# A change to a kernel

A Trainium2 kernel in raw Bass. Each change is traced through the code before it is run; then its result is given, and at the end why.

## The inputs

From the reference program:

~~~python
kernel_name = 'mk_gnn_resnorm_d4_gnn_r16_5ee241'
~~~

The reference program's inputs, by name, type and shape:

~~~text
x: float32 [6250, 16]
src: int32 [200000]
dst: int32 [200000]
edge_attr_16: float32 [200000, 16]
edge_attr_8: float32 [200000, 8]
edge_type_8: int32 [200000]
node_vec1: float32 [6250, 1]
L0_gnn_W_msg: float32 [16, 256]
L0_gnn_b_msg: float32 [256]
L0_gnn_W_attn: float32 [16, 256]
L0_gnn_b_attn: float32 [256]
L1_gnn_W1: float32 [8, 16, 16]
L1_gnn_root1: float32 [16, 16]
L1_gnn_b1: float32 [16]
L1_gnn_W2: float32 [8, 16, 16]
L1_gnn_root2: float32 [16, 16]
L1_gnn_b2: float32 [16]
L2_gnn_W_msg_tp: float32 [16, 8, 16]
L2_gnn_W_msg_lin: float32 [16, 16]
L2_gnn_W_upd_tp: float32 [16, 16, 16]
L2_gnn_W_upd_lin: float32 [16, 16]
L3_gnn_edge_w: float32 [3, 8, 256]
L3_gnn_edge_b: float32 [3, 256]
L3_gnn_root_w: float32 [3, 16, 16]
L3_gnn_root_b: float32 [3, 16]
L3_gnn_bn_gamma: float32 [2, 16]
L3_gnn_bn_beta: float32 [2, 16]
L3_gnn_pred_w: float32 [16, 16]
L3_gnn_pred_b: float32 [16]
~~~

## The kernel

This version passes the check below. Parts that the changes do not touch are left out, as marked.

~~~python
from contextlib import ExitStack
import concourse.bass as bass
from concourse import mybir
F32 = mybir.dt.float32
I32 = mybir.dt.int32
I16 = mybir.dt.int16
BF16 = mybir.dt.bfloat16
F32R = mybir.dt.float32r
ALU = mybir.AluOpType
ACT = mybir.ActivationFunctionType
X = mybir.AxisListType.X
N, D = 6250, 16
EDGES, E = 200000, 200704
NP, NJ, JT = 6272, 56, 49
CH, T = 128, 1568
# ... lines 16 to 18 left out
TB0, NB0 = 8, 196
# ... lines 20 to 30 left out
TWO = range(2)
# ... lines 32 to 45 left out
    def at(self, n):
        return self.sem, n + self.base
# ... lines 48 to 56 left out
    def on(self, d):
        return Blk(self.i, self.k + d, self.n, self.tb, self.u)
    def count(self, per, more):
        return self.i * (self.u * per) + (self.k * per + more)
# ... lines 61 to 64 left out
def due(count):
    return not isinstance(count, int) or count > 0
# ... lines 67 to 87 left out
def program(nc, io, out):
    ctx = ExitStack()
    with ctx:
# ... lines 91 to 99 left out
        def dram(name, shape, dt=F32):
            return nc.dram_tensor(name, shape, dt, kind="Internal").ap()
        V, S, PE, PO, SP = nc.vector, nc.scalar, nc.tensor, nc.gpsimd, nc.sync
        table8 = dram("node_table8", (NP, 8 * D))
        table9 = dram("node_table9", (NP, 9 * D))
        sums = dram("running_sums", (E + 8, D))
# ... lines 106 to 122 left out
        before = sb("chain_mask", [CH, CH])
# ... lines 124 to 146 left out
        PS = ctx.enter_context(nc.psum_tensor("PS", [128, 8, 512], F32))
# ... lines 148 to 176 left out
        dst_c = io["dst"].rearrange("(p t) -> p t", p=CH)
        ea8_c = io["edge_attr_8"].rearrange("(p t) f -> p t f", p=CH)
        src_c = io["src"].rearrange("(p t) -> p t", p=CH)
        dst_blocks = io["dst"].rearrange("(b t) -> b t", t=32)
# ... lines 181 to 189 left out
        def setup_sync():
# ... lines 191 to 196 left out
            SP.dma_start(xn[:, 0:48, :], io["x"][0:6144, :].rearrange("(j p) f -> p j f", p=128)).then_inc(*x_in.up(16))
            SP.dma_start(xn[0:N - 6144, 48, :], io["x"][6144:N, :]).then_inc(*x_in.up(16))
# ... lines 199 to 362 left out
        def pair(name):
            return [sem(f"{name}{k}") for k in TWO]
        def four(name):
            return [sem(f"{name}{k}") for k in range(U0)]
        waug = sb("waug", [128, 2 * C2], F32, L)
        idx = [sb(f"idx{k}", [CH, TB0], I32, L) for k in range(U0)]
        flb = [sb(f"flb{k}", [CH, TB0, 3], F32, L) for k in range(U0)]
        h = [sb(f"h{k}", [CH, TB0, D], F32, L) for k in range(U0)]
        efT = [sb(f"efT{k}", [128, 2, CH], F32, L) for k in range(U0)]
        M = [sb(f"M{k}", [CH, TB0, C2], F32, L) for k in TWO]
        ST = [sb(f"ST{k}", [CH, 2, TB0, C2], F32, L) for k in range(U0)]
        minus = sb("minus_ident", [128, 128], F32, L)
        e2 = sb("e2", [CH, TB0, C2], F32, L)
        PX = [sb(f"PX{k}", [CH, 2, TB0, C2], F32, L) for k in range(U0)]
        wa = PS[0:CH, 0:2, :].rearrange("p b (t c) -> p (b t) c", c=C2)
        wm = PS[0:CH, 2:4, :].rearrange("p b (t c) -> p (b t) c", c=C2)
        below = PS[0:CH, 4:8, :].rearrange("p b (t c) -> p (b t) c", c=C2)
        cf = [sb(f"cf{k}", [CH, C2], F32, L) for k in TWO]
        SEARCH_PER, SEARCH_TAIL, SEARCH_VECTOR_TAIL = 2, 16, 8
        SEARCH_2 = U0 * (SEARCH_TAIL - SEARCH_VECTOR_TAIL) + 2
        found = ExitStack()
        g2 = sb("lasts_got", [128, JT, LASTS], I32, found)
        g3 = g2[:, :, :].rearrange("p j c -> p (j c)")[:, 0:JT * 32].rearrange("p (j c) -> p j c", c=32)
        def search_pool(js):
            if js[0] == 0:
                PO.wait_ge(*full_up.next())
                PO.nop(nofuse=True)
            for j in js:
                PO.indirect_dma_start(g2[:, j, :], None, io["dst_lasts"],
                                      bass.IndirectOffsetOnAxis(ap=at_i[0][:, j:j + 1], axis=0)).then_inc(*lasts_in.up(16))
        def search_pool_2(js):
            if js[0] == 0:
                PO.wait_ge(*block_up.next())
                PO.nop(nofuse=True)
            for j in js:
                PO.indirect_dma_start(g3[:, j, :], None, dst_blocks,
                                      bass.IndirectOffsetOnAxis(ap=at_i[1][:, j:j + 1], axis=0)).then_inc(*block_in.up(16))
        def search_vector():
            at_most = g2[:, :, :].bitcast(F32)
            V.wait_ge(*lasts_in.next(16 * JT))
            V.tensor_tensor(at_most, g2[:, :, :], bc(nid[:, :], LASTS, 2), ALU.is_le).then_inc(*vd.up())
            V.wait_ge(*vd.now())
            V.tensor_reduce(at_f[:, :], at_most, X, ALU.add).then_inc(*vd.up())
            V.wait_ge(*vd.now())
            V.scalar_tensor_tensor(out=at_f[:, :], in0=full[:, :], scalar=float(LASTS), in1=at_f[:, :],
                                   op0=ALU.mult, op1=ALU.add).then_inc(*vd.up())
            V.wait_ge(*vd.now())
            V.tensor_scalar(at_f[:, :], at_f[:, :], float(E // 32 - 1), None, ALU.min).then_inc(*vd.up())
            V.wait_ge(*vd.now())
            V.tensor_copy(at_i[1][:, :], at_f[:, :]).then_inc(*block_up.up())
        def count_in_blocks():
            at_most = g3.bitcast(F32)
            V.wait_ge(*block_in.next(16 * JT))
            V.tensor_tensor(at_most, g3, bc(nid[:, :], 32, 2), ALU.is_le).then_inc(*vd.up())
            V.wait_ge(*vd.now())
            V.tensor_reduce(has[:, :], at_most, X, ALU.add).then_inc(*vd.up())
            V.wait_ge(*vd.now())
            V.scalar_tensor_tensor(out=upto[:, 1:], in0=at_f[:, :], scalar=32.0, in1=has[:, :],
                                   op0=ALU.mult, op1=ALU.add).then_inc(*v2t.up())
        def search_vector_2():
            V.wait_ge(*t2v.next())
            V.tensor_tensor(has[:, :], upto[:, 1:], PS[:, 0, 0:JT], ALU.is_gt).then_inc(*vd.up())
            V.tensor_scalar(at_f[:, :], upto[:, 1:], -1.0 - E, None, ALU.add).then_inc(*vd.up())
            V.tensor_scalar(begin_f[:, :], PS[:, 0, 0:JT], -float(SKIP), None, ALU.add).then_inc(*vd.up())
            V.tensor_copy(first_idx[:, :], first_of[:, :]).then_inc(*vd.up())
            V.wait_ge(*vd.now())
            V.tensor_tensor(at_f[:, :], at_f[:, :], has[:, :], ALU.mult).then_inc(*vd.up())
            V.tensor_tensor(begin_f[:, :], begin_f[:, :], has[:, :], ALU.mult).then_inc(*vd.up())
            V.wait_ge(*vd.now())
            V.tensor_scalar(begin_idx[:, :], begin_f[:, :], float(SKIP), None, ALU.add).then_inc(*vd.up())
            V.tensor_scalar(end_idx[:, 0:JT], at_f[:, :], float(E), None, ALU.add).then_inc(*vd.up())
            V.wait_ge(*vd.now())
        def search_tensor():
            PE.wait_ge(*v2t.next())
            PE.matmul(PS[:, 0, 0:JT], down[0][:, :], upto[:, 1:], start=True, stop=False)
            PE.matmul(PS[:, 0, 0:JT], down[1][:, :], upto[:, 0:JT], start=False, stop=True).then_inc(*t2v.up())
        l_clear, w_in = signal("l0_cleared"), signal("l0_weights")
        l_ix = four("l_ix")
        l_in, l_fl, l_g, l_st, l_ms = four("l_in"), four("l_fl"), four("l_g"), four("l_st"), four("l_ms")
        l_wa, l_wm, l_e2, l_fw, l_bw, l_a = sem("l_wa"), sem("l_wm"), sem("l_e2"), sem("l_fw"), sem("l_bw"), sem("l_a")
# ... lines 443 to 450 stand in the diff
        m_rows_c = m_rows.rearrange("(p t) c -> p t c", p=CH)
        def l0_first_vector():
            V.tensor_scalar(minus[:, :], ident[:, :], -1.0, None, ALU.mult).then_inc(*l_clear.up())
            V.memset(waug[:, :], 0.0).then_inc(*l_clear.up())
            V.memset(M[1][:, TB0 - 1, :], 0.0).then_inc(*l_clear.up())
            V.memset(ST[U0 - 1][:, :, TB0 - 1, :], 0.0).then_inc(*l_clear.up())
            V.wait_ge(*l_clear.now())
        def l0_first_sync():
            SP.wait_ge(*l_clear.next(4))
            for q in range(4):
                for o, w, b in ((0, "L0_gnn_W_attn", "L0_gnn_b_attn"), (C2, "L0_gnn_W_msg", "L0_gnn_b_msg")):
                    SP.dma_start(waug[32 * q:32 * q + D, o:o + C2], io[w]).then_inc(*w_in.up(16))
                    SP.dma_start(waug[32 * q + D:32 * q + D + 1, o:o + C2], io[b].rearrange("(a n) -> a n", a=1))\
                        .then_inc(*w_in.up(16))
            SP.wait_ge(*w_in.now())
        def l0_sync():
            def load_sources(b):
                if due(n := b.slot(16 * TB0, 0)):
                    SP.wait_ge(l_g[b.k], n)
                    SP.nop(nofuse=True)
                SP.dma_start(idx[b.k][:, :], src_c[:, b.cols()]).then_inc(l_ix[b.k], 16)
            def load_in(b):
                if due(n := b.on(-U0).count(2, 2)):
                    SP.wait_ge(l_wm, n)
                    SP.nop(nofuse=True)
                SP.dma_start(efT[b.k][:, :, :], io["edge_attr_16_t"][:, bass.ds(b.i * (2 * U0) + 2 * b.k, 2), :])\
                    .then_inc(l_in[b.k], 16)
            def load_fl(b):
                if due(n := b.on(-U0).count(TB0, TB0)):
                    SP.wait_ge(l_s, n)
                    SP.nop(nofuse=True)
                SP.dma_start(flb[b.k][:, :, :], flags[:, b.cols(), :]).then_inc(l_fl[b.k], 16)
            def store_sums(b):
                SP.wait_ge(l_s, b.count(TB0, TB0))
                SP.nop(nofuse=True)
                for c in TWO:
                    SP.dma_start(s_rows_c[c][:, b.cols(), :], ST[b.k][:, c, :, :]).then_inc(l_st[b.k], 16)
            def store_maxima(b):
                SP.wait_ge(l_bw, b.count(TB0 - 1, TB0 - 1))
                SP.nop(nofuse=True)
                SP.dma_start(m_rows_c[:, b.cols(), :], M[b.k % 2][:, :, :]).then_inc(l_ms[b.k], 16)
            def first(b):
                for k in range(3):
                    load_sources(b.on(k))
                load_in(b)
                load_fl(b)
                load_in(b.on(1))
            def body(b):
                if b.on(3).exists():
                    load_sources(b.on(3))
                if b.on(2).exists():
                    load_in(b.on(2))
                if b.on(1).exists():
                    load_fl(b.on(1))
                if b.on(-1).exists():
                    store_maxima(b.on(-1))
                if b.on(-2).exists():
                    store_sums(b.on(-2))
            def last(b):
                store_maxima(b)
                store_sums(b.on(-1))
                store_sums(b)
            loop(SP, body, NB0, TB0, first=first, last=last, u=U0)
            for k in range(U0):
                SP.wait_ge(l_st[k], 32 * NB0 // U0)
                SP.wait_ge(l_ms[k], 16 * NB0 // U0)
        def l0_pool():
            def gather(b):
                PO.wait_ge(l_ix[b.k], b.slot(16, 16))
                if due(n := b.on(-U0).count(1, 1)):
                    PO.wait_ge(l_t, n)
                    PO.nop(nofuse=True)
# ... lines 523 to 529 stand in the diff
                    n = U0 * b.i + b.k - (NB0 - U0 * SEARCH_TAIL)
                    if n < SEARCH_2 and SEARCH_PER * n < JT:
                        search_pool(range(SEARCH_PER * n, min(SEARCH_PER * n + SEARCH_PER, JT)))
                    m = n - SEARCH_2
                    if m >= 0 and SEARCH_PER * m < JT:
                        search_pool_2(range(SEARCH_PER * m, min(SEARCH_PER * m + SEARCH_PER, JT)))
            loop(PO, gather, NB0, TB0, u=U0, tail=SEARCH_TAIL)
        def l0_tensor():
            def weigh(b, half, message):
                if message:
                    if due(m := b.count(2, half)):
# ... lines 541 to 581 stand in the diff
                for n in (3, 2, 1, 0):
                    less_maxima(b, n)
                search_tensor()
                weigh(b.on(-1), 1, 1)
                weigh(b, 0, 1)
                weigh(b, 1, 1)
            loop(PE, body, NB0, TB0, first=first, last=last, u=U0)
        def l0_scalar():
            def exp_half(b, half):
                S.wait_ge(l_le, b.count(2, 2 - half))
                if due(n := b.on(-U0).count(TB0, TB0)):
                    S.wait_ge(l_s, n)
# ... lines 594 to 604 stand in the diff
                act.then_inc(l_x, 1)
            loop(S, body, NB0, TB0, u=U0)
# ... lines 607 to 615 stand in the diff
            def forward(b, q):
# ... lines 617 to 630 stand in the diff
                if due(k := b.count(TB0 - 1, n)):
                    V.wait_ge(l_bw, k)
                V.scalar_tensor_tensor(out=m[:, q, :], in0=m[:, q + 1, :], scalar=flb[b.k][:, q, 2:3],
                                       in1=m[:, q, :], op0=ALU.add, op1=ALU.max).then_inc(l_bw, 1)
            def factor(b):
                V.wait_ge(l_bw, b.count(TB0 - 1, TB0 - 1))
                if due(n := b.on(-2).count(1, 1)):
                    V.wait_ge(l_q, n)
                V.scalar_tensor_tensor(out=cf[b.k % 2][:, :], in0=M[1 - b.k % 2][:, TB0 - 1, :],
                                       scalar=flb[b.k][:, 0, 0:1], in1=M[b.k % 2][:, 0, :],
                                       op0=ALU.add, op1=ALU.subtract).then_inc(l_a, 1)
            def exp_by_source(b):
                P = PX[b.k]
                V.wait_ge(l_ex, b.count(3, 3))
                if due(n := b.on(-U0).count(TB0, TB0)):
                    V.wait_ge(l_s, n)
                V.tensor_tensor(P[:, 1, 0:OWN, :].rearrange("p t (i o) -> p t i o", i=D),
                                P[:, 0, 0:OWN, :].rearrange("p t (i o) -> p t i o", i=D),
                                bc(h[b.k][:, 0:OWN, :], D, 3), ALU.mult).then_inc(l_t, 1)
            def carried(b):
                if due(n := b.slot(32, 0)):
                    V.wait_ge(l_st[b.k], n)
                V.wait_ge(l_ex, b.count(3, 3))
                if due(n := b.count(TB0, 0)):
                    V.wait_ge(l_s, n)
                V.tensor_tensor(ST[b.k][:, :, 0, :], ST[(b.k - 1) % U0][:, :, TB0 - 1, :],
                                bc(cf[b.k % 2][:, :], 2, 1), ALU.mult).then_inc(l_q, 1)
            def messages(b, half):
                ts = slice(4 * half, 4 * half + 4)
                P = PX[b.k]
                V.wait_ge(l_t, b.count(1, 1))
                if half:
                    V.wait_ge(l_x, b.count(1, 1))
                V.wait_ge(l_wm, b.count(2, half + 1))
# ... lines 665 to 678 stand in the diff
                if a:
                    backward(a, 0)
                if c:
# ... lines 682 to 699 stand in the diff
                    sum_step(c, 0)
                if a:
                    backward(a, 6)
                forward(b, 0)
                if a:
                    factor(a)
                if c:
# ... lines 707 to 717 stand in the diff
                    count_in_blocks()
            def last(b):
                backward(b, 0)
                carried(b.on(-1))
                backward(b, 1)
                exp_by_source(b.on(-1))
                for n in range(2, TB0 - 1):
                    backward(b, n)
                factor(b)
                for c in (b.on(-1), b):
# ... lines 728 to 739 stand in the diff
        l0_first_sync()
        nc.all_engine_barrier()
        l0_sync()
        l0_pool()
        l0_tensor()
        l0_scalar()
        l0_vector()
        nc.all_engine_barrier()
        found.close()
        end = TB0 - 1
        last_m, last_s = M[1][:, end, :], ST[U0 - 1][:, :, end, :]
        mT = [sb(f"mT{k}", [128, 3, CH + 1], F32, L) for k in TWO]
        w1 = sb("w1", [128, CH], F32, L)
        w2 = sb("w2", [128, CH], F32, L)
        rsc = sb("rsc", [128, CH], F32, L)
        inT = sb("inT", [128, 3, CH], F32, L)
        px = PX[0][:, :, :, :].rearrange("p a t c -> p (a t c)")
        carry, got, mt = px[:, 0:3 * C2], px[:, 3 * C2:6 * C2], px[:, 6 * C2:7 * C2]
        ea = px[:, 7 * C2:9 * C2].rearrange("p (a c) -> p a c", a=2)
        q_got, q_new, q_put = signal("rows_got"), signal("rows_merged"), signal("rows_put")
        def two_of(ap):
            return ap.rearrange("p (a c) -> p a c", a=2)
        def chain_tensor():
            for k in TWO:
                for c in range(3):
                    of = last_s[:, c - 1, 128 * k:128 * k + 128] if c else last_m[:, 128 * k:128 * k + 128]
                    PE.transpose(PS[:, c, 0:CH], of, ident[0:CH, 0:CH]).then_inc(*t2v.up())
                PE.wait_ge(*v2t.next(3))
                for c in range(3):
                    PE.transpose(PS[0:CH, 4 + c, 0:128], mT[k][:, c, 0:CH], ident[:, :]).then_inc(*t2v.up())
        def chain_scalar():
            for k in TWO:
                S.wait_ge(*v2s.next(2))
                S.activation(w1[:, :], w1[:, :], ACT.Exp).then_inc(*s2v.up())
                S.activation(w2[:, :], w2[:, :], ACT.Exp).then_inc(*s2v.up())
            S.wait_ge(*v2s.next(2))
            S.activation(ea[:, :, :], ea[:, :, :], ACT.Exp).then_inc(*s2v.up())
        def chain_pool():
            PO.indirect_dma_start(got[:, 0:C2], None, m_rows,
                                  bass.IndirectOffsetOnAxis(ap=patch_sum_src[:, 0:1], axis=0)).then_inc(*q_got.up(16))
            for c in TWO:
                PO.indirect_dma_start(got[:, C2 + c * C2:2 * C2 + c * C2], None, s_rows[c],
                                      bass.IndirectOffsetOnAxis(ap=patch_sum_src[:, 0:1], axis=0)).then_inc(*q_got.up(16))
            PO.wait_ge(*q_new.next())
            PO.nop(nofuse=True)
            for c in TWO:
                PO.indirect_dma_start(s_rows[c], bass.IndirectOffsetOnAxis(ap=patch_sum[:, 0:1], axis=0),
                                      got[:, C2 + c * C2:2 * C2 + c * C2], None, bounds_check=lim_s, oob_is_err=False)\
                    .then_inc(*q_put.up(16))
            PO.wait_ge(*q_put.now())
        def chain_vector():
            V.tensor_scalar(rsc[:, :], cc_row[:, :], BIG, -BIG, ALU.mult, ALU.add).then_inc(*vd.up())
            for k in TWO:
                V.memset(mT[k][:, :, :], 0.0).then_inc(*vd.up())
            for k in TWO:
                V.wait_ge(*t2v.next(3))
                V.wait_ge(*vd.now())
                V.tensor_copy(inT[:, :, :], PS[:, 0:3, 0:CH]).then_inc(*v2t.up())
                V.wait_ge(*v2t.now())
                V.tensor_tensor_scan(mT[k][:, 0, 1:], rsc[:, :], inT[:, 0, :], 0.0, ALU.add, ALU.max).then_inc(*vd.up())
                V.wait_ge(*vd.now())
                V.tensor_tensor(w1[:, :], inT[:, 0, :], mT[k][:, 0, 1:], ALU.subtract).then_inc(*v2s.up())
                V.tensor_tensor(w2[:, :], mT[k][:, 0, 0:CH], rsc[:, :], ALU.add).then_inc(*vd.up())
                V.wait_ge(*vd.now())
                V.tensor_tensor(w2[:, :], w2[:, :], mT[k][:, 0, 1:], ALU.subtract).then_inc(*v2s.up())
                V.wait_ge(*s2v.next(2))
                V.tensor_tensor(inT[:, 1:3, :], inT[:, 1:3, :], bc(w1[:, :], 2, 1), ALU.mult).then_inc(*vd.up())
                V.wait_ge(*vd.now())
                for c in (1, 2):
                    V.tensor_tensor_scan(mT[k][:, c, 1:], w2[:, :], inT[:, c, :], 0.0, ALU.mult, ALU.add)\
                        .then_inc(*v2t.up())
                V.wait_ge(*t2v.next(3))
                V.tensor_copy(carry[:, :].rearrange("p (c h n) -> p c h n", c=3, h=2)[:, :, k, :],
                              PS[0:CH, 4:7, 0:128]).then_inc(*vd.up())
            V.wait_ge(*vd.now())
            V.wait_ge(*q_got.next(48))
            V.tensor_tensor(mt[:, :], got[:, 0:C2], carry[:, 0:C2], ALU.max).then_inc(*vd.up())
            V.wait_ge(*vd.now())
            V.tensor_tensor(ea[:, 0, :], got[:, 0:C2], mt[:, :], ALU.subtract).then_inc(*v2s.up())
            V.tensor_tensor(ea[:, 1, :], carry[:, 0:C2], mt[:, :], ALU.subtract).then_inc(*v2s.up())
# ... lines 820 to 835 left out
        def rows_pool():
            for k in range(7):
                for j in range(7):
                    for c in TWO:
                        PO.indirect_dma_start(rb[k][:, j, c * C2:c * C2 + C2], None, s_rows[c],
# ... lines 841 to 905 left out
        def times_tensor(more=False):
            PE.wait_ge(*bd_up.next())
            PE.wait_ge(*xT_up.next())
            for k in range(7):
                mm = PE.matmul(PS[:, 2 + k // 4, 128 * (k % 4):128 * (k % 4) + 128],
                               xT[:, 128 * k:128 * k + 128], blockdiag[:, :, :].rearrange("p g o -> p (g o)"), start=(not more or k % 4 == 0), stop=not more)
            mm.then_inc(*prod_up.up())
        def carried_tensor():
            for g in range(NPG):
                PE.wait_ge(*node_up.next())
                for j in range(4 * g, min(4 * g + 4, JT)):
                    mm = PE.matmul(prod_ps[:, D * j:D * j + D], node_of[g % 3][:, 128 * (j % 4):128 * (j % 4) + 128], carried[:, :],
                                   start=False, stop=(j in (31, JT - 1)))
                mm.then_inc(*node_used.up())
# ... lines 920 to 955 left out
        more = sb("more", [CH, 2, 8], F32, L)
# ... lines 957 to 966 left out
        def coef_sync():
            SP.dma_start(tyi[:, :], io["edge_type_8"].rearrange("(p t) -> p t", p=CH)).then_inc(*ty_in.up(16))
# ... lines 969 to 993 left out
        def coef_vector():
# ... lines 995 to 1013 left out
            for k, (row, of) in enumerate(((fr, last_of), (fr, first_of), (lr, last_of), (lr, first_of))):
                V.tensor_scalar(q_[k][:, :], row[:, :], of[:, 0:1], None, ALU.is_equal).then_inc(*vd.up())
# ... lines 1016 to 1156 left out
        def expand_tensor(R, x, wide):
# ... lines 1158 to 1160 left out
            for k in range(7):
# ... lines 1162 to 1164 left out
                for q in range(4):
                    mm = PE.matmul(PS[:, at + q, 0:2 * R * D], xT[:, 128 * k:128 * k + 128],
                                   wide[:, 2 * q:2 * q + 2, :].rearrange("p s n -> p (s n)"))
                mm.then_inc(*tab_ps.up())
# ... lines 1169 to 1195 left out
        def conv(no, name, edge, weights, always=None):
            L, early, expanding = ExitStack(), ExitStack(), ExitStack()
            both = always is not None
            R = 9 if both else 8
# ... lines 1200 to 1205 left out
            yr, yg, run, turned, kp, hot_ = [], [], [], [], [], []
# ... lines 1207 to 1217 left out
            def buffers():
                for k in TWO:
# ... lines 1220 to 1223 left out
                    turned.append(sb(f"{name}turned{k}", [CH, TBC, D], F32, L))
# ... lines 1225 to 1228 left out
            LAG = 2 if both else 1
# ... lines 1230 to 1240 left out
            def rows(b, half, from_):
                return from_[some(b, NG + 16 * half, 16), :].rearrange("(a t) c -> a (t c)", a=1).to_broadcast([128, 2048])
            def load_low(b, half):
                if not make:
                    return
                if due(n := b.on(-1).count(4 * KT, 2 * KT * half + 2 * KT)):
                    SP.wait_ge(*h_oh.at(n))
                    SP.nop(nofuse=True)
                SP.dma_start(rb2[half][:, :], rows(b, half, pick_b)).then_inc(h_rb[half].sem, 16)
            def load_high(b, half):
                if due(n := groups(b.on(-1), 4 * half + 4)):
                    SP.wait_ge(*h_mk.at(n))
                    SP.nop(nofuse=True)
                for h in TWO:
                    of = pick_a[h, some(b, NG + 16 * half, 16), :].rearrange("(a t) c -> a (t c)", a=1)
                    SP.dma_start(ra[half][64 * h:64 * h + 64, :], of.to_broadcast([64, 2048])).then_inc(h_ra[half].sem, 16)
# ... lines 1257 to 1269 left out
            def conv_sync():
                def store_sums(b):
                    SP.wait_ge(*c_tp.at(b.count(1, 1)))
                    SP.nop(nofuse=True)
                    SP.dma_start(sums_c[:, b.cols(), :], turned[b.k][:, :, :]).then_inc(c_st[b.k].sem, 16)
                def first(b):
                    for half in TWO:
                        load_low(b.on(1), half)
                        load_high(b.on(1), half)
# ... lines 1279 to 1293 left out
            def conv_pool():
                def gather(b):
# ... lines 1296 to 1300 left out
                    for q in range(NG):
# ... lines 1302 to 1307 left out
                        PO.indirect_dma_start(to, None, table, bass.IndirectOffsetOnAxis(ap=ix[b.k][:, q:q + 1], axis=0))\
                            .then_inc(c_g[b.k].sem, 16)
                loop(PO, gather, **LOOP)
            def conv_tensor():
                def pick_rows(b, q, m0, m1):
# ... lines 1313 to 1316 left out
                    for m in range(m0, m1):
# ... lines 1318 to 1321 left out
                        mm = PE.matmul(PS[:, 4 + q % 2, :], parts[:, n % 2, n // 2, :],
                                       hot_[q % 2][:, n // 2, :], start=(m == 0), stop=(m == PICKS - 1))
                    if m0 < m1 == PICKS:
                        mm.then_inc(h_g.sem, 1)
                def weigh_rows(b, q):
# ... lines 1327 to 1329 left out
                    for r in range(4):
                        mm = PE.matmul(weighed(q)[:, r, 0:R * D], mx[q % (1 + LAG)][:, 128 * r:128 * r + 128],
                                       every[:, 0:R, :].rearrange("p r o -> p (r o)"))
                    mm.then_inc(h_sel.sem, 1)
# ... lines 1334 to 1364 left out
            def conv_scalar():
# ... lines 1366 to 1384 left out
                def turn(b):
# ... lines 1386 to 1388 left out
                    S.activation(turned[b.k][:, :, :], run[b.k][:, :, :].rearrange("p f t -> p t f"), ACT.Copy)\
# ... lines 1390 to 1587 left out
            def ends_pool():
                for j in range(JT):
                    PO.indirect_dma_start(agg[:, j, :], None, sums,
                                          bass.IndirectOffsetOnAxis(ap=end_idx[:, j:j + 1], axis=0)).then_inc(s_agg, 16)
            def prepare():
# ... lines 1593 to 1596 left out
                for half in TWO:
                    load_low(b, half)
                    load_high(b, half)
# ... lines 1600 to 1651 left out
        def begin_pool():
            PO.wait_ge(*x_done.now())
            PO.nop(nofuse=True)
            for j in range(JT):
                PO.indirect_dma_start(x_first, bass.IndirectOffsetOnAxis(ap=begin_idx[:, j:j + 1], axis=0), xn[:, j, :], None,
# ... lines 1657 to 1659 left out
            PO.indirect_dma_start(chunk_x[:, :], None, x_rows, bass.IndirectOffsetOnAxis(ap=first_idx[:, 0:1], axis=0))\
                .then_inc(*x_put.up(16))
            PO.wait_ge(*x_put.now())
        def conv_by_source(wide):
            L = ExitStack()
            G, HT, HX = TB // 4, TB // 2, TB // 4
            GX = HX * D
# ... lines 1667 to 1693 left out
            dst_cols = io["dst"].rearrange("(p t) -> p t", p=CH)
# ... lines 1695 to 1742 left out
            def m_pool():
                def gather(b):
# ... lines 1745 to 1748 left out
                    for q in range(HT):
                        PO.indirect_dma_start(yg[b.k][:, q, :], None, table8,
                                              bass.IndirectOffsetOnAxis(ap=ix[b.k][:, q:q + 1], axis=0)).then_inc(m_g[b.k], 16)
                loop(PO, gather, NB, TB)
            def m_tensor():
                def turn_x(b):
# ... lines 1755 to 1757 left out
                    for h in TWO:
                        mm = PE.transpose(x_ps[:, 128 * h:128 * h + 128],
                                          xs[:, HX * h:HX * h + HX, :].rearrange("p t f -> p (t f)"), ident[:, :])
                    mm.then_inc(c_turn, 1)
                def rows_of(b, h):
# ... lines 1763 to 1766 left out
                    for t0, t1 in ((0, 4), (4, HX)):
                        mm = PE.matmul(y_ps(h)[:, t0 * 128:t1 * 128], xt[0:GX, h, :],
                                       wide[0:GX, t0:t1, :].rearrange("p t n -> p (t n)"))
                    mm.then_inc(c_y, 1)
                def spread(b, q):
                    PE.wait_ge(c_lhs, b.count(G, q + 1))
                    for two in TWO:
                        j = 2 * q + two
                        PE.wait_ge(c_wd, b.count(2 * G, j + 1))
                        for r in TWO:
                            for part in TWO:
                                for k in TWO:
                                    mm = PE.matmul(PS[:, 6 + k, 0:A7 // 2], lhs[(G * b.k + q) % 2][:, 2 * two + r, part, :],
                                                   hr[(2 * G * b.k + j) % 4][:, r, k * A7 // 2:(k + 1) * A7 // 2],
                                                   start=False, stop=False)
                        mm.then_inc(c_ag, 1)
# ... lines 1783 to 1855 left out
            def m_vector():
# ... lines 1857 to 1860 left out
                def carry_on(b):
# ... lines 1862 to 1871 left out
                    row = xr[b.k][:, :, :].rearrange("p f t -> p (f t)")
                    V.tensor_tensor_scan(row, kx[b.k][:, :, :].rearrange("p f t -> p (f t)"), row, 0.0, ALU.mult, ALU.add)\
                        .then_inc(c_fill, 1)
                def weigh(b, h):
                    if h == 0:
                        V.wait_ge(m_co[b.k], b.slot(16, 16))
                    if h < 2:
                        V.wait_ge(c_y, b.count(2, h + 1))
                        ts = slice(HT + HX * h, HT + HX * h + HX)
                        rows = y_ps(h).rearrange("p (t r o) -> p t r o", t=HX, r=8)
                    else:
                        V.wait_ge(m_g[b.k], b.slot(16 * HT, 16 * HT))
                        ts = slice(0, HT)
                        rows = yg[b.k][:, ts, :].rearrange("p t (r o) -> p t r o", r=8)
                    V.tensor_tensor(yg[b.k][:, ts, :].rearrange("p t (r o) -> p t r o", r=8), rows,
                                    bc(co[b.k][:, ts, :], D, 3), ALU.mult).then_inc(c_pr, 1)
# ... lines 1888 to 1926 left out
                def body(b):
                    pv = b.on(-1) if b.on(-1).exists() else None
                    for q in range(G):
# ... lines 1930 to 1934 left out
                        if q in (0, 1, 2):
                            weigh(b, q)
# ... lines 1937 to 2012 left out
        def log_softmax_scalar():
            S.wait_ge(*soft_up.next())
            S.activation(tn[:, :, :], hn[:, :, :], ACT.Exp).then_inc(*exp_up.up())
# ... lines 2016 to 2018 left out
        typed_convs = [conv(n, f"r{n}", coefs, io["L1_gnn_" + W].rearrange("r i o -> i r o")) for n, W in enumerate(("W1", "W2"))]
        for n, (root, bias) in enumerate((("root1", "b1"), ("root2", "b2"))):
# ... lines 2021 to 2035 left out
            times_sync(io["L1_gnn_" + root])
            row_sync(io["L1_gnn_" + bias])
# ... lines 2038 to 2052 left out
        wide2 = expand_nodes("e2", xn, io["L2_gnn_W_msg_tp"], hold)
# ... lines 2054 to 2059 left out
        def update_sync():
            SP.dma_start(wu[:, :, :], io["L2_gnn_W_upd_tp"].rearrange("(a i) h k -> (i h) a k", a=2)).then_inc(*wu_in.up(16))
            times_sync(io["L2_gnn_W_msg_lin"])
            times_sync(io["L2_gnn_W_upd_lin"])
# ... lines 2064 to 2092 left out
        def update_tensor():
            PE.wait_ge(*wu_in.next(16))
            for n in range(STEPS + 1):
                if n < STEPS:
# ... lines 2097 to 2099 left out
                    for k in range(4):
                        mm = PE.transpose(turned_ps(n)[:, 128 * k:128 * k + 128], zu[n % 4][:, 128 * k:128 * k + 128], ident[:, :])
                    mm.then_inc(*zu_turned.up())
                if n:
                    PE.wait_ge(zt_up.sem, zt_at + n)
                    for k in range(4):
                        mm = PE.matmul(PS[:, 4 + k // 2, (n - 1) * D:n * D], zuT[(n - 1) % 4][:, k, :], wu[:, k % 2, :],
                                       start=(k % 2 == 0), stop=(k % 2 == 1))
                    mm.then_inc(*zu_used.up())
# ... lines 2109 to 2152 left out
            V.wait_ge(*vd.now())
            V.nop().then_inc(*row_used.up())
            V.tensor_tensor(hn[:, :, :], hn[:, :, :], bc(mean[:, :], NJ, 1), ALU.mult).then_inc(*vd.up())
            V.wait_ge(*vd.now())
            V.wait_ge(*row_up.next(16))
            V.tensor_tensor(hn[:, :, :], hn[:, :, :], bc(row_b[:, :], NJ, 1), ALU.add).then_inc(*vd.up())
            V.wait_ge(*vd.now())
            V.nop().then_inc(*row_used.up())
        def batchnorm_tensor():
            column_mean_tensor()
            column_mean_tensor()
        def batchnorm_scalar():
            S.wait_ge(*var_up.next())
            S.activation(mean[:, :], mean[:, :], ACT.Sqrt).then_inc(*std_up.up())
        h3 = xn
        both_convs = [conv(2 + n, f"c{n}", ea8_c, io["L3_gnn_edge_w"][n, :, :].rearrange("j (i o) -> i j o", i=D),
                           io["L3_gnn_edge_b"][n, :].rearrange("(i o) -> i o", i=D)) for n in range(3)]
        for n in range(3):
            prepare, expand, whole = both_convs[n]
            if n == 0:
                prepare()
            expand(h3)
            whole()
            if n < 2:
                both_convs[n + 1][0]()
            times_sync(io["L3_gnn_root_w"][n, :, :])
            row_sync(io["L3_gnn_root_b"][n, :])
            turn_tensor(h3)
            times_tensor(more=True)
            aggregate_vector(2 + n)
            carried_tensor()
            if n < 2:
                row_sync(io["L3_gnn_bn_gamma"][n, :])
                batchnorm_vector()
                batchnorm_tensor()
                batchnorm_scalar()
                row_sync(io["L3_gnn_bn_beta"][n, :])
            relu_vector()
            h3 = hn
        done = signal("x_done")
        stored = again(pick_out)
        def predict_vector():
            turn_vector()
            times_vector()
            V.wait_ge(*row_up.next(16))
            V.tensor_tensor(hn[:, :, :], prod_ps.rearrange("p (j f) -> p j f", f=D), bc(row_b[:, :], NJ, 1), ALU.add)\
                .then_inc(*vd.up())
            layernorm_vector(xn, hn)
            V.wait_ge(*vd.now())
            V.nop().then_inc(*done.up())
        def predict_sync():
            times_sync(io["L3_gnn_pred_w"])
            row_sync(io["L3_gnn_pred_b"])
            SP.wait_ge(*done.next())
            SP.nop(nofuse=True)
            SP.dma_start(out[0:6144, :].rearrange("(j p) f -> p j f", p=128), xn[:, 0:48, :]).then_inc(*stored.up(16))
            SP.dma_start(out[6144:N, :], xn[0:N - 6144, 48, :]).then_inc(*stored.up(16))
            SP.wait_ge(*stored.now())
        predict_vector()
        predict_sync()
        turn_tensor(hn)
        times_tensor()
        layernorm_scalar()
NAMES = ['x', 'src', 'dst', 'edge_attr_16', 'edge_attr_8', 'edge_type_8',
         'L0_gnn_W_msg', 'L0_gnn_b_msg', 'L0_gnn_W_attn', 'L0_gnn_b_attn',
         'L1_gnn_W1', 'L1_gnn_root1', 'L1_gnn_b1', 'L1_gnn_W2', 'L1_gnn_root2', 'L1_gnn_b2',
         'L2_gnn_W_msg_tp', 'L2_gnn_W_msg_lin', 'L2_gnn_W_upd_tp', 'L2_gnn_W_upd_lin',
         'L3_gnn_edge_w', 'L3_gnn_edge_b', 'L3_gnn_root_w', 'L3_gnn_root_b',
         'L3_gnn_bn_gamma', 'L3_gnn_bn_beta', 'L3_gnn_pred_w', 'L3_gnn_pred_b']
def kernel(**inputs):
    import numpy as np
    import concourse.bacc as bacc
    from concourse.bass_utils import run_bass_kernel_spmd
    nc = bacc.Bacc("TRN2", target_bir_lowering=False, num_devices=1)
    arrays, io = {}, {}
    filler = {"src": 0, "dst": N, "edge_attr_16": 0, "edge_attr_8": 0, "edge_type_8": 0}
    for name in NAMES:
        arr = np.asarray(inputs[name])
        if name in filler:
            rest = np.full((E - EDGES,) + arr.shape[1:], filler[name], arr.dtype)
            arr = np.concatenate([arr, rest])
        if name == "edge_attr_16":
            turned = np.zeros((T // 4, 4, 32, CH), arr.dtype)
            turned[:, :, 0:D, :] = arr.reshape(CH, T // 4, 4, D).transpose(1, 2, 3, 0)
            turned[:, :, D, :] = 1
            name, arr = "edge_attr_16_t", turned.reshape(T // 4, 128, CH).transpose(1, 0, 2)
        arr = np.ascontiguousarray(arr)
        if name == "dst":
            lasts = np.ascontiguousarray(arr[31::32].reshape(CH, LASTS))
            arrays["in_dst_lasts"] = lasts
            io["dst_lasts"] = nc.dram_tensor("in_dst_lasts", lasts.shape, mybir.dt.from_np(lasts.dtype), kind="ExternalInput").ap()
        arrays["in_" + name] = arr
        io[name] = nc.dram_tensor("in_" + name, arr.shape, mybir.dt.from_np(arr.dtype), kind="ExternalInput").ap()
    out = nc.dram_tensor("out", (N, D), F32, kind="ExternalOutput").ap()
    program(nc, io, out)
    r = run_bass_kernel_spmd(nc, [arrays], core_ids=[0])
    return r.results[0]["out"]
~~~

## The check

Each version is built for the chip and then run in the instruction-level simulator with its race detector on. The run must end, and the outputs must be finite and agree with the reference within bounds. A version can fail by a data race, a semaphore race, a deadlock, NaN or inf, wrong values, a read of memory that it has not written, or a refusal by the build. The simulator fills memory that was never written with NaN and refuses most reads of bytes that still belong to an earlier tile.

## Change 1, to the kernel above

~~~diff
--- before.py
+++ after.py
@@ -443,8 +443,6 @@
         l_le = sem("l_le")
         l_x = sem("l_x")
         OWN = 4
-        def at(q):
-            return 2 * (q % 4) + q // 4
         l_ex, l_t, l_p, l_q, l_s = sem("l_ex"), sem("l_t"), sem("l_p"), sem("l_q"), sem("l_s")
         lim_s = PO.to_reg(E - 1)
         s_rows_c = [r[0:E, :].rearrange("(p t) c -> p t c", p=CH) for r in s_rows]
@@ -523,7 +521,7 @@
                     PO.wait_ge(l_x, n)
                 PO.nop(nofuse=True)
                 for q in range(TB0):
-                    PO.indirect_dma_start(h[b.k][:, at(q), :], None, io["x"],
+                    PO.indirect_dma_start(h[b.k][:, q, :], None, io["x"],
                                           bass.IndirectOffsetOnAxis(ap=idx[b.k][:, q:q + 1], axis=0))\
                         .then_inc(l_g[b.k], 16)
                 if isinstance(b.i, int) and b.i > 0:
@@ -541,41 +539,41 @@
                         PE.wait_ge(l_p, m)
                 else:
                     PE.wait_ge(l_in[b.k], b.slot(16, 16))
-                    if due(m := b.count(2, 1 - half)):
+                    if due(m := b.count(2, half)):
                         PE.wait_ge(l_e2, m)
-                for q in (2 * half, 2 * half + 1, 2 * half + 4, 2 * half + 5):
+                for q in range(4 * half, 4 * half + 4):
                     row = 32 * (q % 4)
-                    mm = PE.matmul((wm if message else wa)[:, at(q) - 4 * half, :], efT[b.k][row:row + D + 1, q // 4, :],
+                    mm = PE.matmul((wm if message else wa)[:, q - 4 * half, :], efT[b.k][row:row + D + 1, q // 4, :],
                                    waug[row:row + D + 1, C2 * message:C2 * message + C2])
                 mm.then_inc(l_wm if message else l_wa, 1)
             def put_back(b, n):
-                PE.wait_ge(l_e2, b.count(2, 2 - n // 2))
+                PE.wait_ge(l_e2, b.count(2, 1 + n // 2))
                 if due(m := b.on(-1).count(3, 2 - n // 2)):
                     PE.wait_ge(l_ex, m)
                 PE.matmul(PS[0:CH, 4 + n, :], ident[:, :], e2[:, 2 * n:2 * n + 2, :], start=True, stop=False)
             def less_maxima(b, n):
-                PE.wait_ge(l_bw, b.count(TB0 - 1, TB0 - 1 - n))
-                mm = PE.matmul(PS[0:CH, 4 + n, :], minus[:, :], M[b.k % 2][:, n::4, :], start=False, stop=True)
+                PE.wait_ge(l_bw, b.count(TB0 - 1, TB0 - 1 - 2 * n))
+                mm = PE.matmul(PS[0:CH, 4 + n, :], minus[:, :], M[b.k % 2][:, 2 * n:2 * n + 2, :], start=False, stop=True)
                 if n % 2 == 0:
                     mm.then_inc(l_le, 1)
             def first(b):
-                weigh(b, 1, 0)
+                weigh(b, 0, 0)
             def body(b):
                 a = b.on(-1) if b.on(-1).exists() else None
                 c = b.on(-2) if b.on(-2).exists() else None
-                weigh(b, 0, 0)
                 if a:
                     less_maxima(a, 3)
-                if c:
-                    weigh(c, 1, 1)
+                weigh(b, 1, 0)
                 if a:
                     less_maxima(a, 2)
                     less_maxima(a, 1)
                     less_maxima(a, 0)
-                for n in (3, 2, 1, 0):
+                if c:
+                    weigh(c, 1, 1)
+                for n in range(4):
                     put_back(b, n)
                 if b.on(1).exists():
-                    weigh(b.on(1), 1, 0)
+                    weigh(b.on(1), 0, 0)
                 if a:
                     weigh(a, 0, 1)
             def last(b):
@@ -594,11 +592,13 @@
                 S.activation(PX[b.k][:, 0, 4 * half:4 * half + 4, :], below[:, 4 * half:4 * half + 4, :], ACT.Exp).then_inc(l_ex, 1)
             def body(b):
                 exp_half(b, 1)
-                exp_half(b, 0)
-                S.wait_ge(l_a, b.count(1, 1))
-                S.activation(cf[b.k % 2][:, :], cf[b.k % 2][:, :], ACT.Exp).then_inc(l_ex, 1)
-                S.wait_ge(l_ex, b.count(3, 3))
                 for t in range(OWN, TB0):
+                    if t == OWN:
+                        S.wait_ge(l_ex, b.count(3, 1))
+                    if t == OWN + 1:
+                        exp_half(b, 0)
+                        S.wait_ge(l_a, b.count(1, 1))
+                        S.activation(cf[b.k % 2][:, :], cf[b.k % 2][:, :], ACT.Exp).then_inc(l_ex, 1)
                     for i in range(D):
                         act = S.activation(PX[b.k][:, 1, t, D * i:D * i + D], PX[b.k][:, 0, t, D * i:D * i + D], ACT.Copy,
                                            scale=h[b.k][:, t, i:i + 1])
@@ -607,9 +607,9 @@
         def l0_vector():
             def logits(b, half):
                 ts = slice(4 * half, 4 * half + 4)
-                if half == 1:
+                if half == 0:
                     V.wait_ge(l_g[b.k], b.slot(16 * TB0, 16 * TB0))
-                V.wait_ge(l_wa, b.count(2, 2 - half))
+                V.wait_ge(l_wa, b.count(2, 1 + half))
                 V.tensor_tensor(e2[:, ts, :].rearrange("p t (i o) -> p t i o", i=D),
                                 wa[:, :, :].rearrange("p t (i o) -> p t i o", i=D),
                                 bc(h[b.k][:, ts, :], D, 3), ALU.mult).then_inc(l_e2, 1)
@@ -617,14 +617,16 @@
                 m = M[b.k % 2]
                 if q == 0:
                     V.wait_ge(l_fl[b.k], b.slot(16, 16))
-                    V.wait_ge(l_e2, b.count(2, 2))
+                    V.wait_ge(l_e2, b.count(2, 1))
                     if due(n := (b2 := b.on(-2)).slot(16, 16)):
                         V.wait_ge(l_ms[b2.k], n)
+                if q == 4:
+                    V.wait_ge(l_e2, b.count(2, 2))
                 if due(n := b.count(TB0, q)):
                     V.wait_ge(l_fw, n)
                 prev = m[:, q - 1, :] if q else M[1 - b.k % 2][:, TB0 - 1, :]
                 V.scalar_tensor_tensor(out=m[:, q, :], in0=prev, scalar=flb[b.k][:, q, 0:1],
-                                       in1=e2[:, at(q), :], op0=ALU.add, op1=ALU.max).then_inc(l_fw, 1)
+                                       in1=e2[:, q, :], op0=ALU.add, op1=ALU.max).then_inc(l_fw, 1)
             def backward(b, n):
                 q, m = TB0 - 2 - n, M[b.k % 2]
                 V.wait_ge(l_fw, b.count(TB0, TB0))
@@ -665,14 +667,14 @@
                 V.tensor_tensor(P[:, 1, ts, :], wm[:, :, :], P[:, 1, ts, :], ALU.mult).then_inc(l_p, 1)
             def sum_step(b, q):
                 s, P = ST[b.k], PX[b.k]
-                V.wait_ge(l_p, b.count(2, 1 if q < 2 else 2))
+                V.wait_ge(l_p, b.count(2, q // 4 + 1))
                 if q == 0:
                     V.wait_ge(l_q, b.count(1, 1))
-                    V.tensor_tensor(s[:, :, 0, :], s[:, :, 0, :], P[:, :, at(0), :], ALU.add).then_inc(l_s, 1)
+                    V.tensor_tensor(s[:, :, 0, :], s[:, :, 0, :], P[:, :, 0, :], ALU.add).then_inc(l_s, 1)
                 else:
                     V.wait_ge(l_s, b.count(TB0, q))
                     V.scalar_tensor_tensor(out=s[:, :, q, :], in0=s[:, :, q - 1, :], scalar=flb[b.k][:, q, 1:2],
-                                           in1=P[:, :, at(q), :], op0=ALU.mult, op1=ALU.add).then_inc(l_s, 1)
+                                           in1=P[:, :, q, :], op0=ALU.mult, op1=ALU.add).then_inc(l_s, 1)
             def body(b):
                 a = b.on(-1) if b.on(-1).exists() else None
                 c = b.on(-2) if b.on(-2).exists() else None
@@ -682,18 +684,16 @@
                     carried(c)
                 if a:
                     backward(a, 1)
-                logits(b, 1)
+                logits(b, 0)
                 if a:
                     backward(a, 2)
                 if c:
                     exp_by_source(c)
                 if a:
                     backward(a, 3)
+                    backward(a, 4)
                 if c:
                     messages(c, 0)
-                if a:
-                    backward(a, 4)
-                logits(b, 0)
                 if a:
                     backward(a, 5)
                 if c:
@@ -707,11 +707,21 @@
                     sum_step(c, 1)
                 forward(b, 1)
                 if c:
+                    sum_step(c, 2)
+                forward(b, 2)
+                logits(b, 1)
+                forward(b, 3)
+                if c:
+                    sum_step(c, 3)
+                forward(b, 4)
+                if c:
                     messages(c, 1)
-                for q in range(2, TB0):
+                for q in range(5, TB0):
                     forward(b, q)
                     if c:
-                        sum_step(c, q)
+                        sum_step(c, q - 1)
+                if c:
+                    sum_step(c, TB0 - 1)
                 if isinstance(b.i, int) and b.i == NB0 // U0 - SEARCH_VECTOR_TAIL and b.k == 0:
                     search_vector()
                 if isinstance(b.i, int) and b.i == NB0 // U0 - 1 and b.k == U0 - 1:
@@ -728,12 +738,10 @@
                     if c.k == b.k:
                         exp_by_source(c)
                         carried(c)
-                    messages(c, 0)
-                    sum_step(c, 0)
-                    sum_step(c, 1)
-                    messages(c, 1)
-                    for q in range(2, TB0):
-                        sum_step(c, q)
+                    for half in TWO:
+                        messages(c, half)
+                        for q in range(4 * half, 4 * half + 4):
+                            sum_step(c, q)
             loop(V, body, NB0, TB0, last=last, u=U0, head=2, tail=SEARCH_VECTOR_TAIL)
             search_vector_2()
         l0_first_vector()
~~~

### Trace

1. Hunks in order.
- H1 removes `at(q)`, which mapped q = 0..7 to slots 0,2,4,6,1,3,5,7.
- H2: the gather writes `h[b.k][:, q, :]`.
- H3, PE: `weigh` takes q = 4·half..4·half+3 into `wa`/`wm` slot `q - 4*half`, with a new `l_e2` count. `put_back` gets a new `l_e2` count. `less_maxima` reads `M[:, 2n:2n+2]` and waits on `l_bw` at 7−2n. Half 0 now goes first, and `body` is reordered.
- H4, ScalarE: `exp_half(b,0)` and the `cf` Exp move behind the t=4 copies; the `l_ex` wait becomes `count(3,1)`.
- H5, `logits`: the `l_g` wait moves to half 0; `l_wa` count 1+half.
- H6, `forward`: `l_e2` waits at q=0 and q=4; reads `e2[:, q]`.
- H7, `sum_step`: `l_p` count `q//4+1`; reads `P[:, :, q]`.
- H8–H10: VectorE `body` and `last` reordered.

2. Size of C2. Its definition is left out. `wa = PS[0:CH, 0:2, :].rearrange("p b (t c) -> p (b t) c", c=C2)` is multiplied by the broadcast `h` into `e2[:, ts, :]` with 4 slots, so 1024/C2 = 4 and C2 = 256. This agrees with `(i o)` and i = D = 16. Each slot is 256 fp32, half a bank. `wa` slots 0,1 lie in bank 0 and slots 2,3 in bank 1; `wm` slots 0,1 in bank 2 and 2,3 in bank 3.

3. PE row tile per matmul in `weigh`. `row = 32 * (q % 4)`; both operands are `[row:row + D + 1]`, 17 partitions starting at 0, 32, 64 or 96. The Trainium skill, "TensorE: Matmul & The Clock Gate", states that the row tile follows the operands' start partition and that matmuls in distinct row groups run concurrently. The output spans partitions 0:128, all four quadrants.

4. Old bank assignment, half 0: q = 0,1,4,5.
- q=0: row 0, slot 0, bank 0.
- q=1: row 32, slot 2, bank 1.
- q=4: row 0, slot 1, bank 0.
- q=5: row 32, slot 3, bank 1.

Half 1: q = 2,6 give row 64 and slots 0,1 (bank 0); q = 3,7 give row 96 and slots 2,3 (bank 1). Within one call each bank was written from one row tile only. That property came from `at`.

5. New bank assignment, half 0: q = 0..3.
- q=0: row 0, slot 0, bank 0, columns 0:256.
- q=1: row 32, slot 1, bank 0, columns 256:512.
- q=2: row 64, slot 2, bank 1.
- q=3: row 96, slot 3, bank 1.

Half 1 repeats this with `efT[..., 1, :]`. Does anything order q=0 against q=1? The loop body is `row = ...` and `PE.matmul(...)`. The waits stand before the loop, and the only increment is `mm.then_inc(...)` after it. No wait sits between the two matmuls. The Trainium skill, "PSUM — Partial Sum Buffer", states that different row tiles may not access one bank at the same time, that software must synchronise them, and that two such TensorE writes into one bank × quadrant raise the collision error; disjoint columns of a bank do not avoid a collision. In-order start and end of matmuls does not separate them in time, since row tiles overlap. The pair q=0, q=1 is an unordered bank conflict, and so is q=2, q=3. It occurs in `first`, `weigh(b, 0, 0)` of block 0, and in every later call, `wm` included.

6. `wa` handshake. PE order of attention halves: (0,h0), (0,h1), (1,h0), and so on. `l_wa` reaches 2b+1+half, which is what `logits` waits for. `weigh(b,1,0)` waits `l_e2 ≥ 2b+1`, the end of `logits(b,0)`. `weigh(b+1,0,0)` waits 2b+2, the end of `logits(b,1)`. Block 0 half 0 has count 0 and `due` skips it. The counts match for b = 0, 1 and 195.

7. `e2` reuse. `logits(b+1,0)` overwrites `e2[:, 0:4]`, read by `put_back(b,0..1)`. It waits `l_wa ≥ 2b+3`, raised by the last matmul of `weigh(b+1,0,0)`, issued after `put_back(b,0..3)`; matmuls end in program order, so the reads are done. `logits(b+1,1)` waits on a later `l_wa` value still. The VectorE readers `forward(b,q)` finish before `backward(b,0)` passes `l_fw ≥ count(TB0,TB0)`, which precedes `logits(b+1,0)`. `put_back` n=0,1 needs 2b+1 and n=2,3 needs 2b+2: slots 0..3 and 4..7, as written.

8. `below` reuse. `l_ex` order per block is still half 1, half 0, `cf`. `put_back(b,0..1)` writes banks 4,5 after 3(b−1)+2, the end of `exp_half(a,0)`; n=2,3 write banks 6,7 after 3(b−1)+1. `l_le` rises after n=2, then n=0, matching `count(2, 2 - half)`. ScalarE reading banks 6,7 while PE writes 4,5 touches different banks.

9. `less_maxima` on `M`. `backward` step n writes q = 6−n and leaves `l_bw` at n+1. n=3 reads q=6,7 and needs 1; n=2 reads q=4,5 and needs 3; n=1 needs 5; n=0 needs 7. The formula 7−2n gives 1,3,5,7. q=7 is final because `backward` first waits for all forwards. The overwrite by `forward(b+2,0)` follows `logits(b+2,0)`, whose `l_wa` comes after `less_maxima(b,·)` on PE.

10. ScalarE neighbours. The t=4 copies read `PX[:, 0, 4]` after `l_ex ≥ 3b+1`, the end of `exp_half(b,1)`, which also covers t = 5..7. What the removed wait on `count(3,3)` asked beyond `count(3,1)` guarded nothing the copies read: they touch neither slots 0..3 nor `cf`. `h[b.k]` arrives through `l_g`, `logits(b,0)`, `l_e2`, `put_back`, `l_le`. Readers of slots 0..3 and `cf` keep their own `l_ex` wait at `count(3,3)`.

11. Circular waits in a middle trip. `less_maxima(a,3)` needs `backward(a,0)`, first on VectorE. `weigh(b,1,0)` needs `logits(b,0)`, whose `l_wa` came in the previous PE body. `less_maxima(a,0)` needs `backward(a,6)`; `messages(c,0)` ahead of it needs `weigh(c,0,1)` from the previous body. `weigh(c,1,1)` needs `l_p` from `messages(c,0)` and feeds `messages(c,1)`, which stands later. `logits(b,1)` needs only `weigh(b,1,0)`. `put_back(b,·)` needs ScalarE on block a, which needs `l_le(a)` and `factor(a)`, both earlier. `messages(c,1)` needs `l_x(c)`, finished a trip before. No cycle appears.

12. Sum order. `sum_step` runs 0,1,2,3, then `messages(c,1)`, then 4,5,6 inside the loop and 7 after it: eight increments of `l_s`. q ≤ 3 waits for half 0 of `l_p`, q ≥ 4 for half 1. `forward` runs 0..7 once each. Slot q holds edge q in `h`, `wa`, `e2`, `PX` and `M` alike, so the values line up. Shapes and SBUF use are unchanged.

13. Weighing. Counts, data mapping and progress hold in steps 6 to 12. The one fault is step 5: matmuls from row tiles 0 and 32 write bank 0 back to back with no wait, on every schedule, at the very first `weigh`. It is expected to be met before anything else and reported as a PSUM bank conflict. A refusal at build time is the lesser alternative, and a pass would need the conflict to go unreported.

Verdict before the run: it fails with a data race (chance of passing: 12 in 100).

### Result

The version failed with a data race.

~~~text
PsumBankConflict: PSUM bank conflict (core 0): PE WRITE(PS) and the earlier PE WRITE(PS) both use PSUM bank 0, partitions 0-31, and nothing orders them: the earlier instruction is PE instruction #43 and engine PE is only synchronized with PE instructions through #42. PSUM collision: two Tensor Engine matmuls from different row tiles (stationary operands at SBUF partitions 0 and 32, tiling mode 32x128) write the same PSUM bank quadrant (partitions 0-127 and 0-127) without ordering. The PE array runs different row tiles of one tiling mode concurrently; on trn2 this is NRT error 1004 (PSUM_COLLISION) at 4 or more fp32 columns per matmul and silently wrong sums at 1-2 columns.
Prior Instruction I-3027 :  PE Matmult wait:S[l_in0]>=16 out=[dt.float32@PS_set:[[4096, 128], [1, 256]]] in=[dt.float32@waug_set:[[512, 17], [1, 256]], dt.float32@efT0_set:[[256, 17], [1, 128]]] start_tensor_calc=True stop_tensor_calc=True tile_size=(32, 128) tile_position=(0, 0) 
Current Instruction I-3028 :  PE Matmult out=[dt.float32@PS_set+256:[[4096, 128], [1, 256]]] in=[dt.float32@waug_set+16384:[[512, 17], [1, 256]], dt.float32@efT0_set+8192:[[256, 17], [1, 128]]] start_tensor_calc=True stop_tensor_calc=True tile_size=(32, 128) tile_position=(32, 0) 
~~~

## Trying a fix

Step 5 found it: instructions #42 and #43 are q=0 and q=1, row tiles 0 and 32, both in bank 0. Each bank needs one row tile per call. Pairing slots 2r and 2r+1 on row 32r, in `weigh` and the host layout, keeps the natural order.

~~~diff
--- before.py
+++ after.py
@@ -543,6 +543,6 @@
                         PE.wait_ge(l_e2, m)
                 for q in range(4 * half, 4 * half + 4):
-                    row = 32 * (q % 4)
-                    mm = PE.matmul((wm if message else wa)[:, q - 4 * half, :], efT[b.k][row:row + D + 1, q // 4, :],
+                    row = 32 * (q // 2)
+                    mm = PE.matmul((wm if message else wa)[:, q - 4 * half, :], efT[b.k][row:row + D + 1, q % 2, :],
                                    waug[row:row + D + 1, C2 * message:C2 * message + C2])
                 mm.then_inc(l_wm if message else l_wa, 1)
@@ -2242,5 +2242,5 @@
         if name == "edge_attr_16":
             turned = np.zeros((T // 4, 4, 32, CH), arr.dtype)
-            turned[:, :, 0:D, :] = arr.reshape(CH, T // 4, 4, D).transpose(1, 2, 3, 0)
+            turned[:, :, 0:D, :] = arr.reshape(CH, T // 8, 4, 2, D).transpose(1, 3, 2, 4, 0).reshape(T // 4, 4, D, CH)
             turned[:, :, D, :] = 1
             name, arr = "edge_attr_16_t", turned.reshape(T // 4, 128, CH).transpose(1, 0, 2)
~~~

Half 0 uses row 0 for bank 0 and row 32 for bank 1; half 1 uses rows 64 and 96. Calls that reuse a bank stay separated by `l_e2` or `l_p`. Edge 8b+2r+g now sits in group 2b+g, row block r, on both sides. No count or space changes. A left-out reader of `edge_attr_16_t` would get wrong values, and a hidden fault in the reordering is possible; both look unlikely. Chance of passing: 86 in 100.

The patched version passed the check.

The run confirms that one row tile per bank within a `weigh` call passes in the simulator; the patched version was not run on a chip. It cures the fault and adds no wait. The natural slot order stays; the host layout of the edge attributes changes. The `weigh` and `turned` hunks were tested only together. The try says "#42 and #43 are q=0 and q=1": #43 is q=0, and #42 is the last PE instruction with which PE is synchronized.

## Why change 1 failed

The Trainium skill, "PSUM — Partial Sum Buffer", gives the rule: different row tiles may not write one bank × quadrant at once, disjoint columns included, and software must order them. The earlier kernel had the same `row` line; `at` protected it by giving each bank one row tile per call. A chip would be harmed: at 256 columns the skill gives error 1004 (not run).

The trace in hindsight. Step 5 decided it, with the pair q=0, q=1 of the first `weigh`. Two clauses of step 11 go too far, without touching the verdict. `put_back(b,·)` waits on `l_ex` at most for the second rise of block a, which ScalarE reaches before its `l_a` wait, so that `l_ex` wait does not need `factor(a)`. Nor is `l_x(c)` shown to have finished a trip before: ScalarE starts block c only after `less_maxima(c,2)`, one trip before `messages(c,1)`, and only its inputs are raised in that trip. Step 2 derived C2 = 256 without its left-out definition; `[1, 256]` and `PS_set+256` confirm it. Step 11 relied on `messages(c,0)` being gated by `l_wm`, which is printed, and on a VectorE order pieced together from the kernel text and the diff; step 12 took `sum_step(c, 0)` from a printed fragment. The result settles step 13's doubts: the build accepted the kernel and the conflict was reported. The bank 1 pair q=2, q=3 of step 5 was not reached; in the patched version both use row 32. That version keeps the waits and ordering of steps 6 to 12, which passed in the simulator.

To carry over. When a change alters the operand rows of matmuls or the index map that places their outputs in PSUM, list the row tile (operand start partition), bank and quadrants for each matmul issued without an explicit drain, or a wait that shows the earlier one complete, between them. Within such a run, matmuls of one tiling mode must write each bank × quadrant from one row tile only, even at disjoint columns.
